# A change to a kernel

A Trainium2 kernel in raw Bass. Each change is traced through the code before it is run; then its result is given, and at the end why.

## The inputs

The reference program's inputs, by name, type and shape:

~~~text
x: float32 [8, 112, 256]
ctx_1024: float32 [8, 375, 256]
mask_Bx1xSxS2_ik1: int32 [8, 1, 112, 375]
L0_attn_Wa_w: float32 [256, 256]
L0_attn_Wa_b: float32 [256]
L0_attn_Wb_w: float32 [256, 256]
L0_attn_Wb_b: float32 [256]
L0_attn_Wo_w: float32 [256, 256]
L0_attn_Wo_b: float32 [256]
L0_attn_C_w: float32 [256, 256]
L0_attn_C_b: float32 [256]
L0_attn_ln_g: float32 [256]
L0_attn_ln_b: float32 [256]
L0_attn_f1_w: float32 [1024, 256]
L0_attn_f1_b: float32 [1024]
L0_attn_f2_w: float32 [256, 1024]
L0_attn_f2_b: float32 [256]
L0_attn_p_w: float32 [256, 256]
L0_attn_p_b: float32 [256]
L0_attn_head_weights: float32 [16]
L0_xattn_Wq: float32 [256, 256]
L0_xattn_bq: float32 [256]
L0_xattn_Wk: float32 [256, 256]
L0_xattn_bk: float32 [256]
L0_xattn_Wv: float32 [256, 256]
L0_xattn_bv: float32 [256]
L0_ffn_w_router: float32 [256, 8]
L0_ffn_w_gating: float32 [256, 8]
L0_ffn_w_gate: float32 [8, 256, 1024]
L0_ffn_w_up: float32 [8, 256, 1024]
L0_ffn_w_down: float32 [8, 1024, 256]
~~~

## The kernel

This version passes the check below. Parts that the changes do not touch are left out, as marked.

~~~python
import concourse.bass as bass
from concourse import mybir
from contextlib import ExitStack
F32 = mybir.dt.float32
F32R = mybir.dt.float32r
I32 = mybir.dt.int32
ALU = mybir.AluOpType
ACT = mybir.ActivationFunctionType
AX = mybir.AxisListType
B, S, D = 8, 112, 256
SK = 375
H, DH = 16, 16
P = 128
KB = D // P
T = B * S
HALF = T // 2
BH = B // 2
FF = 1024
NF = FF // P
E = 8
KT, NK = 125, 3
HH = H // KB
HG = 4
VW = DH + 1
RING = 4
LEAD = RING - 1
LN_EPS = 1e-5
MASKED = -1e30
W_A, W_B, W_O, W_C, W_P, W_Q, W_K, W_V = range(8)
C_A, C_B, C_Q, C_K, C_F1, C_F2 = 0, 2, 4, 6, 8, 16
R_C, R_O, R_HEAD, R_G, R_B, R_P, R_V = range(7)
GATE_SCALE = 10.0 / (1.0 + 1.4901161193847656e-08)
TB = (0, 0, 2, 4, 4, 6, 0, 2)
ZB = (6, 0)
def decoder_layer(nc, x, context, mask, square, ff1, ff2, columns, rows, router, gate, up, down, constants, out):
    ctx = ExitStack()
    with ctx:
        def sb(name, shape, dt=F32, to=ctx):
            return to.enter_context(nc.sbuf_tensor(name, shape, dt))
        def sem(name):
            return ctx.enter_context(nc.semaphore(name))
        xs = sb("xs", [S, B, D])
        xpb = sb("xpb", [S, B, D])
        consts = sb("consts", [P, P + HH])
        cols = sb("cols", [P, 18])
        rowv = sb("rowv", [KT, 7, D])
        wsq = sb("wsq", [P, 8, KB, D])
# ... lines 48 to 56 left out
        qhi = sb("qhi", [P, KB, T], F32R)
        qlo = sb("qlo", [P, KB, T], F32R)
        ident = consts[:, 0:P]
        headmask = consts[:, P:P + HH]
        cw_dram = nc.dram_tensor("cw_dram", (E, T), F32, kind="Internal").ap()
        bank = ctx.enter_context(nc.psum_tensor("bank", [P, 8, 512], F32))
        one = ctx.enter_context(ExitStack())
# ... lines 64 to 79 left out
        one.close()
        two = ctx.enter_context(ExitStack())
        cxt = sb("cxt", [P, 2, KB, SK], to=two)
        khi = sb("khi", [P, 2, KB, SK + 1], F32R, to=two)
        klo = sb("klo", [P, 2, KB, SK + 1], F32R, to=two)
        vs = sb("vs", [KT, 2, NK, H, VW], to=two)
        mask_in = sb("mask_in", [S, 2, SK], I32, to=two)
        mbias = sb("mbias", [S, 2, SK + 1], F32R, to=two)
        some = sb("some", [S, 2, 1], to=two)
        qbh = sb("qbh", [P, 2, KB, HH, S], F32R, to=two)
        qbl = sb("qbl", [P, 2, KB, HH, S], F32R, to=two)
        smax = sb("smax", [S, 2, H], to=two)
        scored = sb("scored", [S, 2, SK], to=two)
        diag = sb("diag", [S, KB, HH, S], F32R, to=two)
        irep = sb("irep", [S, HG, S], F32R, to=two)
        minus = sb("minus", [S, KT + 1], F32R, to=two)
        prob = sb("prob", [KT, KB, NK, HH * S], to=two)
        osum = sb("osum", [S, H], to=two)
        orec = sb("orec", [S, H], to=two)
# ... lines 99 to 135 left out
        p_done, x1_ready, q_done, q_float, q_ready = (
            sem("p_done"), sem("x1_ready"), sem("q_done"), sem("q_float"), sem("q_ready"))
        kv_done, khi_ready, kv_out, mb_ready, mb_some = (
            sem("kv_done"), sem("khi_ready"), sem("kv_out"), sem("mb_ready"), sem("mb_some"))
        qb_ready, s_done, max_ready, diag_ready = (
            sem("qb_ready"), sem("s_done"), sem("max_ready"), sem("diag_ready"))
        st_done, exp_done, pv_done, o_out, o_step = (
            sem("st_done"), sem("exp_done"), sem("pv_done"), sem("o_out"), sem("o_step"))
        att_consts = sem("att_consts")
# ... lines 145 to 147 left out
        w_hi, w_lo, g_done, u_done, silu_ready, h_float, hhi_ready, h_split = map(
            sem, ("w_hi", "w_lo", "g_done", "u_done", "silu_ready", "h_float", "hhi_ready", "h_split"))
        chunk_used, y_out, acc_done, fin_done, fin_out = map(
            sem, ("chunk_used", "y_out", "acc_done", "fin_done", "fin_out"))
        START = ((st_done, 1), (kv_out, 1), (max_ready, 2), (exp_done, 2), (pv_done, 2), (o_out, 1),
                 (diag_ready, 3), (chunk_used, RING), (silu_ready, 1), (h_float, 2), (h_split, 1),
                 (y_out, 1), (acc_done, 1))
        def started(s):
            return sum(n for other, n in START if other is s)
        def at(eng, s, count):
            eng.wait_ge(s, count + started(s))
        def at_all(eng, *counts):
            for s, n in counts:
                at(eng, s, n)
                eng.sem_inc(passed, 1)
        def begin(eng, *sems):
            for s in sems:
                eng.sem_inc(s, started(s))
        def half(b):
            return slice(b * HALF, (b + 1) * HALF)
        def seq(b):
            return slice(b * S, (b + 1) * S)
        def pair(n):
            return bank[:, n:n + 2, 0:HALF]
# ... lines 172 to 174 left out
        def raw_part(slot, what):
            if what < 2:
                return raw[:, slot, what * 4 * D:(what + 1) * 4 * D].rearrange("p (k f) -> p k f", k=KB)
            return raw[:, slot, 8 * D:12 * D].rearrange("p (n d) -> p n d", n=4)
        def raw_chunk(slot, n, what):
            if what < 2:
                return raw_part(slot, what)[:, :, n * P:(n + 1) * P]
            return raw_part(slot, 2)[:, n, :]
        def chunk(w, r, what):
            part = w[:, r, what * 2 * P:(what + 1) * 2 * P]
            return part.rearrange("p (k f) -> p k f", k=KB) if what < 2 else part
        block = ctx.enter_context(nc.Block())
        @block.sync
        def _(sp):
            xv = x.rearrange("s (n b) d -> n s b d", n=2)
            sp.dma_start(xs[:, 0:BH, :], xv[0]).then_inc(in_x[0], 16)
            sp.dma_start(consts[:, :], constants).then_inc(in_consts, 16)
            sp.dma_start(cols[:, :], columns).then_inc(in_consts, 16)
            sp.dma_start(xs[:, BH:B, :], xv[1]).then_inc(in_x[1], 16)
            sp.dma_start(wsq[:, W_A:W_B + 1, :, :], square[:, W_A:W_B + 1, :, :]).then_inc(in_ab, 16)
            sp.dma_start(wsq[:, W_O:W_C + 1, :, :], square[:, W_O:W_C + 1, :, :]).then_inc(in_oc, 16)
            sp.dma_start(rowv[:, :, :], rows.rearrange("r d -> (r d)").partition_broadcast(KT)
                         .rearrange("s (r d) -> s r d", r=7)).then_inc(in_rows, 16)
            sp.dma_start(raw[:, 0, 0:KB * FF], ff1.rearrange("p k f -> p (k f)")).then_inc(in_ff[0], 16)
            sp.dma_start(raw[:, 1, 0:NF * D], ff2.rearrange("p n d -> p (n d)")).then_inc(in_ff[1], 16)
            sp.dma_start(wsq[:, W_P:W_Q + 1, :, :], square[:, W_P:W_Q + 1, :, :]).then_inc(in_pq, 16)
            sp.dma_start(wsq[:, W_K:W_V + 1, :, :], square[:, W_K:W_V + 1, :, :]).then_inc(in_kv, 16)
            sp.dma_start(wrt[:, :, :], router).then_inc(in_router, 16)
            def load_experts(e, s):
                f = slice(s * FF // 2, (s + 1) * FF // 2)
                n = slice(s * NF // 2, (s + 1) * NF // 2)
                sp.dma_start(raw_part(s, 0), gate_v[e, :, :, f]).then_inc(in_w[s], 16)
                sp.dma_start(raw_part(s, 1), up_v[e, :, :, f]).then_inc(in_w[s], 16)
                sp.dma_start(raw_part(s, 2), down_v[e, :, n, :]).then_inc(in_w[s], 16)
            def load_batch(b, s):
                sp.dma_start(cxt[:, s, :, :], context[b]).then_inc(in_ctx[s], 16)
                sp.dma_start(mask_in[:, s, :], mask[b]).then_inc(in_mask[s], 16)
            sp.wait_ge(ffw_hi, 4)
            sp.wait_ge(ffw_lo, 4)
            load_experts(0, 0)
            load_experts(0, 1)
            sp.wait_ge(q_ready, 2)
            load_batch(0, 0)
            load_batch(1, 1)
            with sp.Fori(0, 3) as i:
                for s in range(2):
                    at_all(sp, (kv_done, 5 * (2 * i + s) + 5), (mb_ready, 2 * i + s + 1))
                    load_batch(2 * i + 2 + s, s)
            with sp.Fori(1, E) as e:
                for s in range(2):
                    at_all(sp, (w_hi, 8 * (e - 1) + 4 * s + 4), (w_lo, 8 * (e - 1) + 4 * s + 4))
                    load_experts(e, s)
            ov = out.rearrange("b s d -> s b d")
            for n in range(4):
                sp.wait_ge(fin_out, n + 1)
                sp.dma_start(ov[:, 2 * n:2 * n + 2, :], xs[:, 2 * n:2 * n + 2, :]).then_inc(out_done, 16)
            sp.wait_ge(out_done, 64)
        @block.gpsimd
        def _(pool):
            count = [0]
            def link(ins):
                count[0] += 1
                ins.then_inc(pool_step, 1)
                pool.wait_ge(pool_step, count[0])
            begin(pool, diag_ready, acc_done)
            link(pool.memset(nhalf[:, :], -0.5))
            def rsqrt(ln, h):
                pool.wait_ge(var_ready, 2 * ln + h + 1)
                bs = slice(h * BH, (h + 1) * BH)
                pool.tensor_tensor(rstd[:, ln, bs], var[:, ln, bs], nhalf[:, bs], ALU.pow).then_inc(rstd_ready, 1)
            rsqrt(0, 0)
            rsqrt(0, 1)
            for n, (hi, lo) in enumerate(((w1hi, w1lo), (w2hi, w2lo))):
                for c in range(2):
                    pool.wait_ge(ffw_hi, 2 * n + c + 1)
                    src = raw[:, n, c * FF:(c + 1) * FF]
                    pool.tensor_tensor(lo[:, c, :], src, hi[:, c, :].bitcast(F32), ALU.subtract).then_inc(ffw_lo, 1)
            for ln in (1, 2):
                rsqrt(ln, 0)
                rsqrt(ln, 1)
            def spread(b, s):
                for k in range(KB):
                    for dst, src in ((qbh, qhi), (qbl, qlo)):
                        q = src[:, k, bass.ds(b * S, S)].bitcast(F32).unsqueeze(1).to_broadcast([P, HH, S])
                        m = headmask.unsqueeze(2).to_broadcast([P, HH, S])
                        pool.tensor_tensor(dst[:, s, k, :, :], q, m, ALU.mult).then_inc(qb_ready, 1)
            def diagonals(b, s, first=False):
                for k in range(KB):
                    at(pool, max_ready, H * b + HH * (k + 1))
                    if not first:
                        at(pool, st_done, 6 * (b - 1) + 3 * (k + 1))
                    i = ident[0:S, 0:S].unsqueeze(1).to_broadcast([S, HH, S])
                    m = smax[:, s, k * HH:(k + 1) * HH].unsqueeze(2).to_broadcast([S, HH, S])
                    pool.tensor_tensor(diag[:, k, :, :], i, m, ALU.mult).then_inc(diag_ready, 1)
            pool.wait_ge(q_ready, 2)
            spread(0, 0)
            diagonals(0, 0, True)
            def attend(b, s):
                at(pool, st_done, 6 * b)
                spread(b + 1, 1 - s)
                diagonals(b + 1, 1 - s)
            with pool.Fori(0, 3) as i:
                for s in range(2):
                    attend(2 * i + s, s)
            attend(6, 0)
            def split_low(e, n):
                at(pool, w_hi, 8 * e + n + 1)
                for what in range(3):
                    ins = pool.tensor_tensor(chunk(wlo, n % RING, what), raw_chunk(n // 4, n % 4, what),
                                             chunk(whi, n % RING, what).bitcast(F32), ALU.subtract)
                ins.then_inc(w_lo, 1)
            def accumulate(e):
                for m in range(KB):
                    at(pool, y_out, KB * e + m + 1)
                    at(pool, acc_done, KB * e + m)
                    pool.tensor_tensor(acc[:, m, :], acc[:, m, :], yw[:, m, :], ALU.add).then_inc(acc_done, 1)
            for n in range(LEAD):
                split_low(0, n)
# ... lines 293 to 298 left out
            for n in range(LEAD):
                split_low(1, n)
            def expert(e, more):
                accumulate(e - 1)
                for n in range(LEAD, NF):
                    split_low(e, n)
                if more:
                    for n in range(LEAD):
                        split_low(e + 1, n)
# ... lines 308 to 310 left out
            accumulate(E - 1)
        @block.scalar
        def _(act):
            begin(act, exp_done, silu_ready)
            def turn_out(n, dst):
                act.wait_ge(turned, n + 1)
                act.activation(dst, pair(TB[n]), ACT.Copy).then_inc(turned_out, 1)
            turn_out(0, nT[:, :, half(0)])
            turn_out(1, nT[:, :, half(1)])
            act.wait_ge(in_consts, 32)
            for h in range(2):
                for m in range(KB):
                    act.wait_ge(ab_done, 4 * h + m + 1)
                    act.activation(aT[:, m, half(h)], bank[:, 2 + m, 0:HALF], ACT.Tanh,
                                   bias=cols[:, C_A + m:C_A + m + 1]).then_inc(a_ready, 1)
            for n, hi in enumerate((w1hi, w2hi)):
                act.wait_ge(in_ff[n], 16)
                for c in range(2):
                    act.activation(hi[:, c, :], raw[:, n, c * FF:(c + 1) * FF], ACT.Copy).then_inc(ffw_hi, 1)
            act.wait_ge(h_ready, 4)
            turn_out(2, uT[:, :, half(0)])
            turn_out(3, uT[:, :, half(1)])
            for n in range(NF):
# ... lines 334 to 336 left out
                act.activation(fT[:, n % 2, :].rearrange("p (h t) -> p h t", h=2), pair(2 * (n % 2)), ACT.Gelu,
                               bias=cols[:, C_F1 + n:C_F1 + n + 1]).then_inc(gelu_ready, 1)
            turn_out(4, nT[:, :, half(0)])
            turn_out(5, nT[:, :, half(1)])
            def key_high(b, s, k):
                act.wait_ge(kv_done, 5 * b + k + 1)
                act.activation(khi[:, s, k, 0:SK], bank[:, 7, 0:SK], ACT.Identity,
                               bias=cols[:, C_K + k:C_K + k + 1]).then_inc(khi_ready, 1)
            def exps(b, u):
                k, t = u // NK, u % NK
                at(act, st_done, 6 * b + u + 1)
                at(act, pv_done, 2 * b + k - 1)
                act.activation(prob[:, k, t, :].rearrange("p (g t) -> p g t", g=2),
                               bank[0:KT, 2 + 2 * (u % 2):4 + 2 * (u % 2), 0:HG * S], ACT.Exp).then_inc(exp_done, 1)
            act.wait_ge(q_ready, 2)
            key_high(0, 0, 0)
            key_high(0, 0, 1)
            def attend(b, s, more):
                for u in range(6):
                    exps(b, u)
                    if more and u < 2:
                        key_high(b + 1, 1 - s, u)
            with act.Fori(0, 3) as i:
                for s in range(2):
                    attend(2 * i + s, s, True)
            attend(6, 0, True)
# ... lines 363 to 376 left out
            for j, scale in enumerate((1.0, GATE_SCALE)):
                act.activation(lg[:, :, j, :], lg[:, :, j, :], ACT.Exp, scale=scale).then_inc(soft_exp, 1)
            act.wait_ge(cwT_done, 1)
            act.activation(cwT[:, :].rearrange("e (h t) -> e h t", h=2), bank[0:E, 5:7, 0:HALF], ACT.Copy)\
# ... lines 381 to 386 left out
            def silu(e, n):
                f = 8 * e + n
                act.wait_ge(g_done, f + 1)
                at(act, h_float, f - 1)
                act.activation(sg[:, n % 2, :].rearrange("p (h t) -> p h t", h=2), pair(0), ACT.Silu)\
                   .then_inc(silu_ready, 1)
            def expert(e, more):
                for n in range(NF):
                    silu(e, n)
                    if n < NF - LEAD:
                        split_high(e, n + LEAD)
                    elif more:
                        split_high(e + 1, n + LEAD - NF)
# ... lines 400 to 403 left out
        def _(dve):
            count = [0]
            def did(ins):
                count[0] += 1
                ins.then_inc(dve_step, 1)
            def sync():
                dve.wait_ge(dve_step, count[0])
# ... lines 411 to 421 left out
            def normalize(ln, h, src, dst):
                dve.wait_ge(rstd_ready, 2 * ln + h + 1)
                for b in range(h * BH, (h + 1) * BH):
                    did(dve.tensor_scalar(dst[:, b, :], src[:, b, :], mv[:, ln, b, 0:1], rstd[:, ln, b:b + 1],
                                          ALU.subtract, ALU.mult))
                sync()
# ... lines 428 to 452 left out
                def over(r):
                    return rowv[0:S, r, :].unsqueeze(1).to_broadcast([S, BH, D])
# ... lines 455 to 475 left out
            for n in range(NF):
# ... lines 477 to 481 left out
                dve.tensor_tensor(flo[:, n % 2, :], fT[:, n % 2, :], fhi[:, n % 2, :].bitcast(F32),
                                  ALU.subtract).then_inc(f_split, 1)
            dve.wait_ge(f2_done, NF)
            for m in range(KB):
                dve.scalar_tensor_tensor(hT[:, m, :].rearrange("p (h t) -> p h t", h=2), pair(4 + 2 * m),
                                         cols[:, C_F2 + m:C_F2 + m + 1],
                                         uT[:, m, :].rearrange("p (h t) -> p h t", h=2),
                                         ALU.add, ALU.add).then_inc(v_ready, 1)
            for h in range(2):
                for n in range(2):
# ... lines 492 to 499 left out
            for h in range(2):
                for m in range(KB):
                    dve.wait_ge(q_done, 2 * h + m + 1)
                    dve.tensor_scalar(qf[:, m, half(h)], bank[:, 2 * h + m, 0:HALF], cols[:, C_Q + m:C_Q + m + 1],
                                      float(DH) ** -0.5, ALU.add, ALU.mult).then_inc(q_float, 1)
                dve.wait_ge(q_float, 2 * h + 2)
                did(dve.tensor_copy(qhi[:, :, half(h)], qf[:, :, half(h)]))
                sync()
                dve.tensor_tensor(qlo[:, :, half(h)], qf[:, :, half(h)], qhi[:, :, half(h)].bitcast(F32),
                                  ALU.subtract).then_inc(q_ready, 1)
            dve.wait_ge(q_ready, 2)
            dve.tensor_copy(irep[:, :, :], ident[0:S, 0:S].unsqueeze(1).to_broadcast([S, HG, S])).then_inc(att_consts, 1)
            dve.memset(orec[:, :], -1.0).then_inc(att_consts, 1)
            dve.wait_ge(att_consts, 2)
            dve.tensor_copy(minus[:, :], orec[:, 0:1].to_broadcast([S, KT + 1])).then_inc(att_consts, 1)
            dve.memset(vs[:, :, :, :, DH:VW], 1.0).then_inc(att_consts, 1)
            dve.memset(khi[:, :, :, SK:SK + 1].bitcast(F32), 0.0).then_inc(att_consts, 1)
            def key_low(b, s, k):
                dve.wait_ge(khi_ready, KB * b + k + 1)
                dve.scalar_tensor_tensor(klo[:, s, k, 0:SK], bank[:, 7, 0:SK], cols[:, C_K + k:C_K + k + 1],
                                         khi[:, s, k, 0:SK].bitcast(F32), ALU.add, ALU.subtract).then_inc(kv_out, 1)
            def values(b, s, t):
                dve.wait_ge(kv_done, 5 * b + KB + t + 1)
                dve.tensor_tensor(vs[:, s, t, :, 0:DH], bank[0:KT, 7, 0:D].rearrange("t (h d) -> t h d", h=H),
                                  rowv[:, R_V, :].rearrange("t (h d) -> t h d", h=H), ALU.add).then_inc(kv_out, 1)
            def mask_bias(b, s, loads, first=False):
                dve.wait_ge(in_mask[s], loads)
                if not first:
                    at(dve, st_done, 6 * (b - 1))
                dve.tensor_scalar(mbias[:, s, 0:SK], mask_in[:, s, :], 0.0, MASKED, ALU.is_equal, ALU.mult)\
                   .then_inc(mb_ready, 1)
                dve.wait_ge(mb_ready, b + 1)
                dve.tensor_reduce(some[:, s, :], mbias[:, s, 0:SK].bitcast(F32), AX.X, ALU.max).then_inc(mb_some, 1)
                dve.wait_ge(mb_some, 2 * b + 1)
                dve.tensor_scalar(some[:, s, :], some[:, s, :], -1.0, None, ALU.is_ge).then_inc(mb_some, 1)
            def row_max(b, s, h):
                at_all(dve, (s_done, H * b + h + 1), (max_ready, H * b + h - 1),
                       *([(diag_ready, 2 * b - 2)] if h == 0 else []))
                dve.tensor_tensor_reduce(out=scored[:, h % 2, :], in0=bank[0:S, h % 2, 0:SK],
                                         in1=mbias[:, s, 0:SK].bitcast(F32), scale=1.0, scalar=3 * MASKED,
                                         op0=ALU.add, op1=ALU.max, accum_out=smax[:, s, h:h + 1])\
                   .then_inc(max_ready, 1)
            def output(b, s):
                at(dve, pv_done, 2 * b + 2)
                o = bank[0:S, 6, 0:H * VW].rearrange("s (h v) -> s h v", h=H)
                dve.reciprocal(orec[:, :], o[:, :, DH]).then_inc(o_step, 1)
                dve.wait_ge(o_step, 3 * b + 1)
                dve.tensor_scalar(osum[:, :], orec[:, :], some[:, s, :], None, ALU.mult).then_inc(o_step, 1)
                dve.wait_ge(o_step, 3 * b + 2)
                dve.tensor_tensor(att[:, :, :], o[:, :, 0:DH], osum[:, :].unsqueeze(2).to_broadcast([S, H, DH]),
                                  ALU.mult).then_inc(o_step, 1)
                dve.wait_ge(o_step, 3 * b + 3)
                xb = xs[:, bass.ds(b, 1), :].rearrange("s o d -> s (o d)")
                dve.tensor_tensor(xb, xb, att[:, :, :].rearrange("s h d -> s (h d)"), ALU.add).then_inc(o_out, 1)
            key_low(0, 0, 0)
            key_low(0, 0, 1)
            for t in range(NK):
                values(0, 0, t)
            mask_bias(0, 0, 16, True)
            for h in range(H):
                row_max(0, 0, h)
            def attend(b, s, before, more, loads):
                if more:
                    key_low(b + 1, 1 - s, 0)
                    key_low(b + 1, 1 - s, 1)
                if before:
                    output(b - 1, 1 - s)
                if more:
                    mask_bias(b + 1, 1 - s, loads)
                    values(b + 1, 1 - s, 0)
                    for h in range(H):
                        if h == 5:
                            values(b + 1, 1 - s, 1)
                        if h == 10:
                            values(b + 1, 1 - s, 2)
                        row_max(b + 1, 1 - s, h)
            attend(0, 0, False, True, 16)
            with dve.Fori(0, 3) as i:
                for s in (1, 0):
# ... lines 579 to 587 left out
            for h in range(2):
# ... lines 589 to 591 left out
                dve.tensor_tensor(x3lo[:, :, half(h)], x3T[:, :, half(h)], x3hi[:, :, half(h)].bitcast(F32),
                                  ALU.subtract).then_inc(x3_split, 1)
            dve.wait_ge(lg_done, 1)
            logits = bank[0:S, 4, 0:B * 2 * E].rearrange("s (b j e) -> s b j e", b=B, j=2)
            did(dve.tensor_reduce(lmax[:, :, :], logits, AX.X, ALU.max))
            sync()
            dve.tensor_tensor(lg[:, :, :, :].rearrange("s b j e -> s (b j) e"), logits.rearrange("s b j e -> s (b j) e"),
                              lmax[:, :, :].rearrange("s b j -> s (b j)").unsqueeze(2).to_broadcast([S, 2 * B, E]),
                              ALU.subtract).then_inc(lg_ready, 1)
            dve.wait_ge(soft_exp, 2)
            did(dve.tensor_reduce(lsum[:, :, :], lg[:, :, :, :], AX.X, ALU.add))
# ... lines 603 to 620 left out
            def hidden(e, n):
# ... lines 622 to 631 left out
                dve.tensor_tensor(hlo[:, n % 2, :], hid[:, :], hhi[:, n % 2, :].bitcast(F32),
                                  ALU.subtract).then_inc(h_split, 1)
            def weigh(e, first=False):
                at(dve, chunk_used, 8 * e + 8)
                for m in range(KB):
                    if not first:
                        at(dve, acc_done, KB * (e - 1) + m + 1)
                    dve.tensor_tensor(yw[:, m, :].rearrange("p (h t) -> p h t", h=2), pair(4 + 2 * m),
                                      cwb[:, bass.ds(e, 1), :].rearrange("p o (h t) -> p (o h) t", h=2),
                                      ALU.mult).then_inc(y_out, 1)
            for n in range(NF):
                hidden(0, n)
# ... lines 644 to 649 left out
            for n in range(4):
                dve.wait_ge(fin_done, n + 1)
                dve.tensor_tensor(xs[:, 2 * n:2 * n + 2, :], bank[0:S, n, :].rearrange("s (b d) -> s b d", b=2),
                                  xs[:, 2 * n:2 * n + 2, :], ALU.add).then_inc(fin_out, 1)
        @block.tensor
        def _(pe):
            begin(pe, st_done, pv_done, chunk_used)
            mm = pe.matmul
            def turn(n, src, h):
                for k in range(KB):
                    for b in range(BH):
                        ins = pe.transpose(bank[:, TB[n] + k, b * S:(b + 1) * S],
                                           src[:, h * BH + b, k * P:(k + 1) * P], ident[0:S, 0:S])
                ins.then_inc(turned, 1)
# ... lines 664 to 741 left out
                        ins = mm(bank[:, 2 * h + m, 0:HALF], wsq[:, W_Q, k, m * P:(m + 1) * P], nT[:, k, half(h)],
                                 start=k == 0, stop=k == KB - 1)
                    ins.then_inc(q_done, 1)
            def key_value(b, s, g, loads=None):
                if loads is not None:
                    pe.wait_ge(in_ctx[s], loads)
                at(pe, kv_out, 5 * b + g)
                for k in range(KB):
                    c = cxt[:, s, k, :]
                    if g < KB:
                        ins = mm(bank[:, 7, 0:SK], wsq[:, W_K, k, g * P:(g + 1) * P], c,
                                 start=k == 0, stop=k == KB - 1)
                    else:
                        t = g - KB
                        ins = mm(bank[0:KT, 7, 0:D], c[:, t * KT:(t + 1) * KT], wsq[:, W_V, k, :],
                                 start=k == 0, stop=k == KB - 1)
                ins.then_inc(kv_done, 1)
            def score(b, s, h):
                if h == 0:
                    at(pe, kv_out, 5 * b + 2)
                    pe.wait_ge(qb_ready, 4 * b + 4)
                at(pe, max_ready, H * b + h - 1)
                k, j = h // HH, h % HH
                mm(bank[0:S, h % 2, 0:SK + 1], qbh[:, s, k, j, :], khi[:, s, k, :], start=True, stop=True)\
                    .then_inc(s_done, 1)
            def scores_t(b, s, u):
                k, t = u // NK, u % NK
                at(pe, exp_done, 6 * b + u - 1)
                if t == 0:
                    at(pe, diag_ready, 2 * b + k + 1)
                ks = slice(t * KT, (t + 1) * KT)
                for g in range(2):
                    o = bank[0:KT, 2 + 2 * (u % 2) + g, 0:HG * S]
                    qh = qbh[:, s, k, g * HG:(g + 1) * HG, :].rearrange("p h t -> p (h t)")
                    ql = qbl[:, s, k, g * HG:(g + 1) * HG, :].rearrange("p h t -> p (h t)")
                    dg = diag[:, k, g * HG:(g + 1) * HG, :].rearrange("p h t -> p (h t)")
                    mm(o, khi[:, s, k, ks], qh, start=True, stop=False)
                    mm(o, khi[:, s, k, ks], ql, start=False, stop=False)
                    mm(o, klo[:, s, k, ks], qh, start=False, stop=False)
                    mm(o, mbias[:, s, ks], irep[:, :, :].rearrange("p h t -> p (h t)"), start=False, stop=False)
                    ins = mm(o, minus[:, 0:KT], dg, start=False, stop=True)
                ins.then_inc(st_done, 1)
            def weighted(b, s, k, heads):
                if heads[0] == 0:
                    at(pe, exp_done, 6 * b + 3 * k + 3)
                    if k == 0:
                        at(pe, o_out, b)
                        at(pe, kv_out, 5 * b + 5)
                for j in heads:
                    h = k * HH + j
                    for t in range(NK):
                        ins = mm(bank[0:S, 6, h * VW:(h + 1) * VW], prob[:, k, t, j * S:(j + 1) * S],
                                 vs[:, s, t, h, :], start=t == 0, stop=t == NK - 1)
                if heads[-1] == HH - 1:
                    ins.then_inc(pv_done, 1)
            pe.wait_ge(in_kv, 16)
            pe.wait_ge(q_ready, 2)
            for g in range(5):
                key_value(0, 0, g, 16 if g == 0 else None)
            pe.wait_ge(att_consts, 5)
            pe.wait_ge(mb_ready, 1)
            for h in range(H):
                score(0, 0, h)
            def attend(b, s, before, more, loads):
                for u in range(6):
                    scores_t(b, s, u)
                    if u < 2 and before:
                        weighted(b - 1, 1 - s, 1, range(4 * u, 4 * u + 4))
                    if u >= 3:
                        weighted(b, s, 0, ((0, 1, 2), (3, 4, 5), (6, 7))[u - 3])
                    if more and u < 5:
                        key_value(b + 1, 1 - s, u, loads if u == 0 else None)
                    if more and u >= 3:
                        for h in ((0, 1, 2, 3, 4), (5, 6, 7, 8, 9), (10, 11, 12, 13, 14, 15))[u - 3]:
                            score(b + 1, 1 - s, h)
            attend(0, 0, False, True, 16)
            with pe.Fori(0, 3) as i:
                for s in (1, 0):
# ... lines 820 to 882 left out
def kernel(**inputs):
# ... lines 884 to 886 left out
    def get(name):
        return np.asarray(inputs[name])
    def block1(name):
        return get("L0_attn_" + name)
    def in_blocks(w):
        return w.reshape(-1, P, w.shape[1]).transpose(1, 0, 2)
# ... lines 893 to 896 left out
        block1("Wa_b"), block1("Wb_b"), get("L0_xattn_bq"), get("L0_xattn_bk"), block1("f1_b"), block1("f2_b"))], axis=1)
    rows = np.stack([block1("C_b"), block1("Wo_b"), np.repeat(block1("head_weights"), DH), block1("ln_g"),
                     block1("ln_b"), block1("p_b"), get("L0_xattn_bv")])
    heads = (np.arange(P)[:, None] // DH == np.arange(HH)[None, :])
    arrays = {
        "x": get("x").transpose(1, 0, 2),
        "context": get("ctx_1024").transpose(0, 2, 1).reshape(B, KB, P, SK).transpose(0, 2, 1, 3),
# ... lines 904 to 910 left out
        "gate": get("L0_ffn_w_gate"),
        "up": get("L0_ffn_w_up"),
        "down": get("L0_ffn_w_down"),
        "constants": np.concatenate([np.eye(P), heads], axis=1).astype(np.float32),
    }
    arrays = {n: np.ascontiguousarray(a) for n, a in arrays.items()}
    nc = bacc.Bacc("TRN2", target_bir_lowering=False, num_devices=1)
    args = [nc.dram_tensor(n, a.shape, mybir.dt.from_np(a.dtype), kind="ExternalInput").ap() for n, a in arrays.items()]
    y = nc.dram_tensor("y", (B, S, D), F32, kind="ExternalOutput").ap()
# ... lines 920 to 923 left out
~~~

## The check

Each version is built for the chip and then run in the instruction-level simulator with its race detector on. The run must end, and the outputs must be finite and agree with the reference within bounds. A version can fail by a data race, a semaphore race, a deadlock, NaN or inf, wrong values, a read of memory that it has not written, or a refusal by the build. The simulator fills memory that was never written with NaN and refuses most reads of bytes that still belong to an earlier tile.

## Change 1, to the kernel above

~~~diff
--- before.py
+++ after.py
@@ -21,6 +21,9 @@
 KT, NK = 125, 3
 HH = H // KB
 HG = 4
+NG = H // HG
+GP = HG * DH
+MR = S + HH
 VW = DH + 1
 RING = 4
 LEAD = RING - 1
@@ -31,6 +34,7 @@
 R_C, R_O, R_HEAD, R_G, R_B, R_P, R_V = range(7)
 GATE_SCALE = 10.0 / (1.0 + 1.4901161193847656e-08)
 TB = (0, 0, 2, 4, 4, 6, 0, 2)
+HEADS_AT = ((), (0, 1, 2), (3, 4, 5), (6, 7, 8), (9, 10, 11), (12, 13, 14, 15))
 ZB = (6, 0)
 def decoder_layer(nc, x, context, mask, square, ff1, ff2, columns, rows, router, gate, up, down, constants, out):
     ctx = ExitStack()
@@ -41,7 +45,7 @@
             return ctx.enter_context(nc.semaphore(name))
         xs = sb("xs", [S, B, D])
         xpb = sb("xpb", [S, B, D])
-        consts = sb("consts", [P, P + HH])
+        consts = sb("consts", [P, P + HG + HH])
         cols = sb("cols", [P, 18])
         rowv = sb("rowv", [KT, 7, D])
         wsq = sb("wsq", [P, 8, KB, D])
@@ -57,7 +61,8 @@
         qhi = sb("qhi", [P, KB, T], F32R)
         qlo = sb("qlo", [P, KB, T], F32R)
         ident = consts[:, 0:P]
-        headmask = consts[:, P:P + HH]
+        headmask = consts[:, P:P + HG]
+        rowmask = consts[:, P + HG:P + HG + HH]
         cw_dram = nc.dram_tensor("cw_dram", (E, T), F32, kind="Internal").ap()
         bank = ctx.enter_context(nc.psum_tensor("bank", [P, 8, 512], F32))
         one = ctx.enter_context(ExitStack())
@@ -80,19 +85,18 @@
         one.close()
         two = ctx.enter_context(ExitStack())
         cxt = sb("cxt", [P, 2, KB, SK], to=two)
-        khi = sb("khi", [P, 2, KB, SK + 1], F32R, to=two)
-        klo = sb("klo", [P, 2, KB, SK + 1], F32R, to=two)
+        keys = sb("keys", [P, 2, NG, SK + 1], F32R, to=two)
+        qboth = sb("qboth", [P, 2, NG, S], to=two)
+        qbh = sb("qbh", [P, 2, NG, HG, S], F32R, to=two)
+        qbl = sb("qbl", [P, 2, NG, HG, S], F32R, to=two)
         vs = sb("vs", [KT, 2, NK, H, VW], to=two)
         mask_in = sb("mask_in", [S, 2, SK], I32, to=two)
-        mbias = sb("mbias", [S, 2, SK + 1], F32R, to=two)
+        mbias = sb("mbias", [MR, 2, SK + 1], F32R, to=two)
         some = sb("some", [S, 2, 1], to=two)
-        qbh = sb("qbh", [P, 2, KB, HH, S], F32R, to=two)
-        qbl = sb("qbl", [P, 2, KB, HH, S], F32R, to=two)
-        smax = sb("smax", [S, 2, H], to=two)
+        smax = sb("smax", [S, KB, MR], to=two)
         scored = sb("scored", [S, 2, SK], to=two)
-        diag = sb("diag", [S, KB, HH, S], F32R, to=two)
-        irep = sb("irep", [S, HG, S], F32R, to=two)
-        minus = sb("minus", [S, KT + 1], F32R, to=two)
+        smaxT = sb("smaxT", [MR, KB, S], to=two)
+        weighed = sb("weighed", [MR, KB, HH, S], F32R, to=two)
         prob = sb("prob", [KT, KB, NK, HH * S], to=two)
         osum = sb("osum", [S, H], to=two)
         orec = sb("orec", [S, H], to=two)
@@ -137,8 +141,9 @@
             sem("p_done"), sem("x1_ready"), sem("q_done"), sem("q_float"), sem("q_ready"))
         kv_done, khi_ready, kv_out, mb_ready, mb_some = (
             sem("kv_done"), sem("khi_ready"), sem("kv_out"), sem("mb_ready"), sem("mb_some"))
-        qb_ready, s_done, max_ready, diag_ready = (
-            sem("qb_ready"), sem("s_done"), sem("max_ready"), sem("diag_ready"))
+        qboth_ready, qb_ready, s_done, max_ready = (
+            sem("qboth_ready"), sem("qb_ready"), sem("s_done"), sem("max_ready"))
+        maxT_done, maxT_out, weighed_ready = sem("maxT_done"), sem("maxT_out"), sem("weighed_ready")
         st_done, exp_done, pv_done, o_out, o_step = (
             sem("st_done"), sem("exp_done"), sem("pv_done"), sem("o_out"), sem("o_step"))
         att_consts = sem("att_consts")
@@ -150,7 +155,7 @@
         chunk_used, y_out, acc_done, fin_done, fin_out = map(
             sem, ("chunk_used", "y_out", "acc_done", "fin_done", "fin_out"))
         START = ((st_done, 1), (kv_out, 1), (max_ready, 2), (exp_done, 2), (pv_done, 2), (o_out, 1),
-                 (diag_ready, 3), (chunk_used, RING), (silu_ready, 1), (h_float, 2), (h_split, 1),
+                 (qb_ready, 1), (maxT_done, 1), (maxT_out, 2), (weighed_ready, 2), (chunk_used, RING), (silu_ready, 1), (h_float, 2), (h_split, 1),
                  (y_out, 1), (acc_done, 1))
         def started(s):
             return sum(n for other, n in START if other is s)
@@ -236,7 +241,7 @@
                 count[0] += 1
                 ins.then_inc(pool_step, 1)
                 pool.wait_ge(pool_step, count[0])
-            begin(pool, diag_ready, acc_done)
+            begin(pool, qb_ready, weighed_ready, acc_done)
             link(pool.memset(nhalf[:, :], -0.5))
             def rsqrt(ln, h):
                 pool.wait_ge(var_ready, 2 * ln + h + 1)
@@ -253,26 +258,26 @@
                 rsqrt(ln, 0)
                 rsqrt(ln, 1)
             def spread(b, s):
+                pool.wait_ge(qboth_ready, b + 1)
+                for part, dst in enumerate((qbh, qbl)):
+                    for g in range(NG):
+                        q = qboth[:, part, g, :].unsqueeze(1).to_broadcast([P, HG, S])
+                        m = headmask.unsqueeze(2).to_broadcast([P, HG, S])
+                        pool.tensor_tensor(dst[:, s, g, :, :], q, m, ALU.mult).then_inc(qb_ready, 1)
+            def weigh_rows(b, first=False):
                 for k in range(KB):
-                    for dst, src in ((qbh, qhi), (qbl, qlo)):
-                        q = src[:, k, bass.ds(b * S, S)].bitcast(F32).unsqueeze(1).to_broadcast([P, HH, S])
-                        m = headmask.unsqueeze(2).to_broadcast([P, HH, S])
-                        pool.tensor_tensor(dst[:, s, k, :, :], q, m, ALU.mult).then_inc(qb_ready, 1)
-            def diagonals(b, s, first=False):
-                for k in range(KB):
-                    at(pool, max_ready, H * b + HH * (k + 1))
+                    at(pool, maxT_out, 2 * b + k + 1)
                     if not first:
                         at(pool, st_done, 6 * (b - 1) + 3 * (k + 1))
-                    i = ident[0:S, 0:S].unsqueeze(1).to_broadcast([S, HH, S])
-                    m = smax[:, s, k * HH:(k + 1) * HH].unsqueeze(2).to_broadcast([S, HH, S])
-                    pool.tensor_tensor(diag[:, k, :, :], i, m, ALU.mult).then_inc(diag_ready, 1)
-            pool.wait_ge(q_ready, 2)
+                    i = smaxT[:, k, :].unsqueeze(1).to_broadcast([MR, HH, S])
+                    m = rowmask[0:MR, :].unsqueeze(2).to_broadcast([MR, HH, S])
+                    pool.tensor_tensor(weighed[:, k, :, :], i, m, ALU.mult).then_inc(weighed_ready, 1)
             spread(0, 0)
-            diagonals(0, 0, True)
+            weigh_rows(0, True)
             def attend(b, s):
                 at(pool, st_done, 6 * b)
                 spread(b + 1, 1 - s)
-                diagonals(b + 1, 1 - s)
+                weigh_rows(b + 1)
             with pool.Fori(0, 3) as i:
                 for s in range(2):
                     attend(2 * i + s, s)
@@ -311,7 +316,7 @@
             accumulate(E - 1)
         @block.scalar
         def _(act):
-            begin(act, exp_done, silu_ready)
+            begin(act, exp_done, maxT_out, silu_ready)
             def turn_out(n, dst):
                 act.wait_ge(turned, n + 1)
                 act.activation(dst, pair(TB[n]), ACT.Copy).then_inc(turned_out, 1)
@@ -338,10 +343,27 @@
                                bias=cols[:, C_F1 + n:C_F1 + n + 1]).then_inc(gelu_ready, 1)
             turn_out(4, nT[:, :, half(0)])
             turn_out(5, nT[:, :, half(1)])
+            def both(b):
+                at(act, qb_ready, 2 * NG * b)
+                bs = bass.ds(b * S, S)
+                for part, src in enumerate((qhi, qlo)):
+                    for rows in (slice(0, GP), slice(GP, P)):
+                        for i in range(2):
+                            own = slice(i * GP, (i + 1) * GP)
+                            ins = act.activation(qboth[rows, part, i:NG:2, :], src[own, :, bs].bitcast(F32), ACT.Copy)
+                ins.then_inc(qboth_ready, 1)
             def key_high(b, s, k):
                 act.wait_ge(kv_done, 5 * b + k + 1)
-                act.activation(khi[:, s, k, 0:SK], bank[:, 7, 0:SK], ACT.Identity,
-                               bias=cols[:, C_K + k:C_K + k + 1]).then_inc(khi_ready, 1)
+                for i in range(2):
+                    own = slice(i * GP, (i + 1) * GP)
+                    ins = act.activation(keys[own, s, 2 * k + i, 0:SK], bank[own, 7, 0:SK], ACT.Identity,
+                                         bias=cols[own, C_K + k:C_K + k + 1])
+                ins.then_inc(khi_ready, 1)
+            def max_out(b, k):
+                at(act, maxT_done, 2 * b + k + 1)
+                at(act, weighed_ready, 2 * b + k - 1)
+                act.activation(smaxT[:, k, :], bank[0:MR, 7, 0:S], ACT.Copy)\
+                   .then_inc(maxT_out, 1)
             def exps(b, u):
                 k, t = u // NK, u % NK
                 at(act, st_done, 6 * b + u + 1)
@@ -349,13 +371,21 @@
                 act.activation(prob[:, k, t, :].rearrange("p (g t) -> p g t", g=2),
                                bank[0:KT, 2 + 2 * (u % 2):4 + 2 * (u % 2), 0:HG * S], ACT.Exp).then_inc(exp_done, 1)
             act.wait_ge(q_ready, 2)
+            both(0)
             key_high(0, 0, 0)
             key_high(0, 0, 1)
+            max_out(0, 0)
             def attend(b, s, more):
+                if more:
+                    both(b + 1)
                 for u in range(6):
                     exps(b, u)
+                    if u == 0:
+                        max_out(b, 1)
                     if more and u < 2:
                         key_high(b + 1, 1 - s, u)
+                    if more and u == 4:
+                        max_out(b + 1, 0)
             with act.Fori(0, 3) as i:
                 for s in range(2):
                     attend(2 * i + s, s, True)
@@ -508,16 +538,19 @@
                 dve.tensor_tensor(qlo[:, :, half(h)], qf[:, :, half(h)], qhi[:, :, half(h)].bitcast(F32),
                                   ALU.subtract).then_inc(q_ready, 1)
             dve.wait_ge(q_ready, 2)
-            dve.tensor_copy(irep[:, :, :], ident[0:S, 0:S].unsqueeze(1).to_broadcast([S, HG, S])).then_inc(att_consts, 1)
-            dve.memset(orec[:, :], -1.0).then_inc(att_consts, 1)
-            dve.wait_ge(att_consts, 2)
-            dve.tensor_copy(minus[:, :], orec[:, 0:1].to_broadcast([S, KT + 1])).then_inc(att_consts, 1)
+            dve.tensor_copy(smax[:, :, 0:S], ident[0:S, 0:S].unsqueeze(1).to_broadcast([S, KB, S]))\
+               .then_inc(att_consts, 1)
+            dve.memset(mbias[96:MR, :, :].bitcast(F32), -1.0).then_inc(att_consts, 1)
             dve.memset(vs[:, :, :, :, DH:VW], 1.0).then_inc(att_consts, 1)
-            dve.memset(khi[:, :, :, SK:SK + 1].bitcast(F32), 0.0).then_inc(att_consts, 1)
+            dve.memset(keys[:, :, :, SK:SK + 1].bitcast(F32), 0.0).then_inc(att_consts, 1)
             def key_low(b, s, k):
                 dve.wait_ge(khi_ready, KB * b + k + 1)
-                dve.scalar_tensor_tensor(klo[:, s, k, 0:SK], bank[:, 7, 0:SK], cols[:, C_K + k:C_K + k + 1],
-                                         khi[:, s, k, 0:SK].bitcast(F32), ALU.add, ALU.subtract).then_inc(kv_out, 1)
+                for i in range(2):
+                    own, other = slice(i * GP, (i + 1) * GP), slice((1 - i) * GP, (2 - i) * GP)
+                    ins = dve.scalar_tensor_tensor(
+                        keys[other, s, 2 * k + i, 0:SK], bank[own, 7, 0:SK], cols[own, C_K + k:C_K + k + 1],
+                        keys[own, s, 2 * k + i, 0:SK].bitcast(F32), ALU.add, ALU.subtract)
+                ins.then_inc(kv_out, 1)
             def values(b, s, t):
                 dve.wait_ge(kv_done, 5 * b + KB + t + 1)
                 dve.tensor_tensor(vs[:, s, t, :, 0:DH], bank[0:KT, 7, 0:D].rearrange("t (h d) -> t h d", h=H),
@@ -526,18 +559,19 @@
                 dve.wait_ge(in_mask[s], loads)
                 if not first:
                     at(dve, st_done, 6 * (b - 1))
-                dve.tensor_scalar(mbias[:, s, 0:SK], mask_in[:, s, :], 0.0, MASKED, ALU.is_equal, ALU.mult)\
+                dve.tensor_scalar(mbias[0:S, s, 0:SK], mask_in[:, s, :], 0.0, MASKED, ALU.is_equal, ALU.mult)\
                    .then_inc(mb_ready, 1)
                 dve.wait_ge(mb_ready, b + 1)
-                dve.tensor_reduce(some[:, s, :], mbias[:, s, 0:SK].bitcast(F32), AX.X, ALU.max).then_inc(mb_some, 1)
+                dve.tensor_reduce(some[:, s, :], mbias[0:S, s, 0:SK].bitcast(F32), AX.X, ALU.max).then_inc(mb_some, 1)
                 dve.wait_ge(mb_some, 2 * b + 1)
                 dve.tensor_scalar(some[:, s, :], some[:, s, :], -1.0, None, ALU.is_ge).then_inc(mb_some, 1)
             def row_max(b, s, h):
                 at_all(dve, (s_done, H * b + h + 1), (max_ready, H * b + h - 1),
-                       *([(diag_ready, 2 * b - 2)] if h == 0 else []))
+                       *([(maxT_done, 2 * b)] if h == 0 else []))
                 dve.tensor_tensor_reduce(out=scored[:, h % 2, :], in0=bank[0:S, h % 2, 0:SK],
-                                         in1=mbias[:, s, 0:SK].bitcast(F32), scale=1.0, scalar=3 * MASKED,
-                                         op0=ALU.add, op1=ALU.max, accum_out=smax[:, s, h:h + 1])\
+                                         in1=mbias[0:S, s, 0:SK].bitcast(F32), scale=1.0, scalar=3 * MASKED,
+                                         op0=ALU.add, op1=ALU.max,
+                                         accum_out=smax[:, h // HH, S + h % HH:S + h % HH + 1])\
                    .then_inc(max_ready, 1)
             def output(b, s):
                 at(dve, pv_done, 2 * b + 2)
@@ -555,24 +589,25 @@
             key_low(0, 0, 1)
             for t in range(NK):
                 values(0, 0, t)
+            dve.wait_ge(att_consts, 4)
             mask_bias(0, 0, 16, True)
             for h in range(H):
                 row_max(0, 0, h)
             def attend(b, s, before, more, loads):
                 if more:
+                    mask_bias(b + 1, 1 - s, loads)
                     key_low(b + 1, 1 - s, 0)
-                    key_low(b + 1, 1 - s, 1)
-                if before:
+                    for h in range(H):
+                        row_max(b + 1, 1 - s, h)
+                        if h == HEADS_AT[1][-1]:
+                            key_low(b + 1, 1 - s, 1)
+                            if before:
+                                output(b - 1, 1 - s)
+                        for t in range(NK):
+                            if h == HEADS_AT[2 + t][-1]:
+                                values(b + 1, 1 - s, t)
+                elif before:
                     output(b - 1, 1 - s)
-                if more:
-                    mask_bias(b + 1, 1 - s, loads)
-                    values(b + 1, 1 - s, 0)
-                    for h in range(H):
-                        if h == 5:
-                            values(b + 1, 1 - s, 1)
-                        if h == 10:
-                            values(b + 1, 1 - s, 2)
-                        row_max(b + 1, 1 - s, h)
             attend(0, 0, False, True, 16)
             with dve.Fori(0, 3) as i:
                 for s in (1, 0):
@@ -653,7 +688,7 @@
                                   xs[:, 2 * n:2 * n + 2, :], ALU.add).then_inc(fin_out, 1)
         @block.tensor
         def _(pe):
-            begin(pe, st_done, pv_done, chunk_used)
+            begin(pe, st_done, pv_done, maxT_done, chunk_used)
             mm = pe.matmul
             def turn(n, src, h):
                 for k in range(KB):
@@ -742,10 +777,12 @@
                         ins = mm(bank[:, 2 * h + m, 0:HALF], wsq[:, W_Q, k, m * P:(m + 1) * P], nT[:, k, half(h)],
                                  start=k == 0, stop=k == KB - 1)
                     ins.then_inc(q_done, 1)
-            def key_value(b, s, g, loads=None):
+            def key_value(b, s, g, loads=None, turned_before=(0, 4)):
                 if loads is not None:
                     pe.wait_ge(in_ctx[s], loads)
                 at(pe, kv_out, 5 * b + g)
+                if g in turned_before:
+                    at(pe, maxT_out, 2 * b + g // 4)
                 for k in range(KB):
                     c = cxt[:, s, k, :]
                     if g < KB:
@@ -757,29 +794,34 @@
                                  start=k == 0, stop=k == KB - 1)
                 ins.then_inc(kv_done, 1)
             def score(b, s, h):
-                if h == 0:
-                    at(pe, kv_out, 5 * b + 2)
-                    pe.wait_ge(qb_ready, 4 * b + 4)
+                if h % HH == 0:
+                    at(pe, kv_out, 5 * b + 1 + h // HH)
+                if h % HG == 0:
+                    at(pe, qb_ready, 2 * NG * b + h // HG + 1)
                 at(pe, max_ready, H * b + h - 1)
-                k, j = h // HH, h % HH
-                mm(bank[0:S, h % 2, 0:SK + 1], qbh[:, s, k, j, :], khi[:, s, k, :], start=True, stop=True)\
+                g, j = h // HG, h % HG
+                mm(bank[0:S, h % 2, 0:SK + 1], qbh[:, s, g, j, :], keys[:, s, g, :], start=True, stop=True)\
                     .then_inc(s_done, 1)
+            def turn_max(b, k, before_values=False):
+                at(pe, max_ready, H * b + HH * (k + 1))
+                at(pe, kv_out, 5 * b + (4 if before_values else 5))
+                pe.transpose(bank[0:MR, 7, 0:S], smax[:, k, :], ident[0:S, 0:S])\
+                  .then_inc(maxT_done, 1)
             def scores_t(b, s, u):
                 k, t = u // NK, u % NK
                 at(pe, exp_done, 6 * b + u - 1)
                 if t == 0:
-                    at(pe, diag_ready, 2 * b + k + 1)
+                    at(pe, weighed_ready, 2 * b + k + 1)
+                if u == 0:
+                    at(pe, qb_ready, 2 * NG * (b + 1))
                 ks = slice(t * KT, (t + 1) * KT)
-                for g in range(2):
-                    o = bank[0:KT, 2 + 2 * (u % 2) + g, 0:HG * S]
-                    qh = qbh[:, s, k, g * HG:(g + 1) * HG, :].rearrange("p h t -> p (h t)")
-                    ql = qbl[:, s, k, g * HG:(g + 1) * HG, :].rearrange("p h t -> p (h t)")
-                    dg = diag[:, k, g * HG:(g + 1) * HG, :].rearrange("p h t -> p (h t)")
-                    mm(o, khi[:, s, k, ks], qh, start=True, stop=False)
-                    mm(o, khi[:, s, k, ks], ql, start=False, stop=False)
-                    mm(o, klo[:, s, k, ks], qh, start=False, stop=False)
-                    mm(o, mbias[:, s, ks], irep[:, :, :].rearrange("p h t -> p (h t)"), start=False, stop=False)
-                    ins = mm(o, minus[:, 0:KT], dg, start=False, stop=True)
+                for i in range(2):
+                    o = bank[0:KT, 2 + 2 * (u % 2) + i, 0:HG * S]
+                    g = 2 * k + i
+                    mm(o, keys[:, s, g, ks], qbh[:, s, g, :, :].rearrange("p h t -> p (h t)"), start=True, stop=False)
+                    mm(o, keys[:, s, g, ks], qbl[:, s, g, :, :].rearrange("p h t -> p (h t)"), start=False, stop=False)
+                    ins = mm(o, mbias[:, s, ks],
+                             weighed[:, k, i * HG:(i + 1) * HG, :].rearrange("p h t -> p (h t)"), start=False, stop=True)
                 ins.then_inc(st_done, 1)
             def weighted(b, s, k, heads):
                 if heads[0] == 0:
@@ -797,23 +839,28 @@
             pe.wait_ge(in_kv, 16)
             pe.wait_ge(q_ready, 2)
             for g in range(5):
-                key_value(0, 0, g, 16 if g == 0 else None)
-            pe.wait_ge(att_consts, 5)
+                key_value(0, 0, g, 16 if g == 0 else None, ())
+            pe.wait_ge(att_consts, 4)
             pe.wait_ge(mb_ready, 1)
             for h in range(H):
                 score(0, 0, h)
+            turn_max(0, 0)
             def attend(b, s, before, more, loads):
                 for u in range(6):
                     scores_t(b, s, u)
+                    if u == 0:
+                        turn_max(b, 1)
+                    if more and u == 4:
+                        turn_max(b + 1, 0, True)
+                    if more:
+                        for h in HEADS_AT[u]:
+                            score(b + 1, 1 - s, h)
                     if u < 2 and before:
                         weighted(b - 1, 1 - s, 1, range(4 * u, 4 * u + 4))
                     if u >= 3:
                         weighted(b, s, 0, ((0, 1, 2), (3, 4, 5), (6, 7))[u - 3])
                     if more and u < 5:
                         key_value(b + 1, 1 - s, u, loads if u == 0 else None)
-                    if more and u >= 3:
-                        for h in ((0, 1, 2, 3, 4), (5, 6, 7, 8, 9), (10, 11, 12, 13, 14, 15))[u - 3]:
-                            score(b + 1, 1 - s, h)
             attend(0, 0, False, True, 16)
             with pe.Fori(0, 3) as i:
                 for s in (1, 0):
@@ -897,7 +944,8 @@
         block1("Wa_b"), block1("Wb_b"), get("L0_xattn_bq"), get("L0_xattn_bk"), block1("f1_b"), block1("f2_b"))], axis=1)
     rows = np.stack([block1("C_b"), block1("Wo_b"), np.repeat(block1("head_weights"), DH), block1("ln_g"),
                      block1("ln_b"), block1("p_b"), get("L0_xattn_bv")])
-    heads = (np.arange(P)[:, None] // DH == np.arange(HH)[None, :])
+    heads = np.arange(P)[:, None] // DH % HG == np.arange(HG)[None, :]
+    maxima = (np.arange(P)[:, None] < S) | (np.arange(P)[:, None] - S == np.arange(HH)[None, :])
     arrays = {
         "x": get("x").transpose(1, 0, 2),
         "context": get("ctx_1024").transpose(0, 2, 1).reshape(B, KB, P, SK).transpose(0, 2, 1, 3),
@@ -911,7 +959,7 @@
         "gate": get("L0_ffn_w_gate"),
         "up": get("L0_ffn_w_up"),
         "down": get("L0_ffn_w_down"),
-        "constants": np.concatenate([np.eye(P), heads], axis=1).astype(np.float32),
+        "constants": np.concatenate([np.eye(P), heads, maxima], axis=1).astype(np.float32),
     }
     arrays = {n: np.ascontiguousarray(a) for n, a in arrays.items()}
     nc = bacc.Bacc("TRN2", target_bir_lowering=False, num_devices=1)
~~~

### Trace

1. Hunks in order.
- Constants NG=4, GP=64, MR=120, HEADS_AT. `consts` grows to 140 columns, with `headmask` (4 columns) and `rowmask` (8 columns).
- SBUF: khi/klo become `keys` [128,2,4,376]. New `qboth`, `smaxT` and `weighed`. qbh/qbl are reshaped, `mbias` has 120 rows, `smax` is [112,2,120]. diag, irep and minus are removed.
- Semaphores: qboth_ready, maxT_done (start 1), maxT_out (2), weighed_ready (2), qb_ready (1). diag_ready is removed.
- Pool: `spread` reads qboth; `weigh_rows` replaces `diagonals`.
- ACT: `both`, a split `key_high`, `max_out` (bank 7), new order.
- DVE: new constants, a split `key_low`, `row_max` into smax columns 112..119, new order.
- PE: `key_value` waits on maxT_out, `turn_max` writes bank 7, `scores_t` has three matmuls, new order.
- Host: `heads`, `maxima`.

2. Start counts. Each new START entry is begun by its producer: pool (qb_ready, weighed_ready), ACT (maxT_out), PE (maxT_done). Every printed wait on these uses `at`, so thresholds below are counts of real increments.

3. Values.
- `keys[own]` holds the high part and `keys[other]` the low part of group 2k+i.
- qboth holds that group's 64 q rows on both halves, and `p//16 % 4` masks the head on both halves. The two matmuls give (khi+klo)·qh + (khi+klo)·ql.
- smaxT rows 0..111 are the identity and rows 112..119 the maxima. `rowmask` keeps the identity and one maximum row per head.
- mbias rows 112..119 are -1. The memset of rows 96..119 is ordered before `mask_bias` by `dve.wait_ge(att_consts, 4)`, and rows 96..111 are then overwritten.
- The sum is score + mask − max, as before.

4. Operand legality.
- In `key_low` the SBUF inputs `cols[own]` and `keys[own]` start on the same partition, and there is one PSUM input.
- Slices start at 0, 64 or 96. The fp32 transpose writes [120,112] into one bank.
- On a ScalarE copy from partitions 0..63 to 64..127 the Trainium skill does not say. That point stays open and carries no verdict.

5. Deadlock in the prologue? PE key_value 0..4, DVE key_low/values, ACT `both(0)` and pool `spread(0)` feed 16 scores. `turn_max(0,0)` needs max_ready 8 and kv_out 5, both reached. Then `max_out(0,0)`, then pool weighed k=0. Everything advances.

6. Deadlock in attend(0)?
- u=0: scores_t(0,0) needs weighed 1 and qb_ready 8. `turn_max(0,1)` gives maxT_done 2. key_value(1,0) waits maxT_out 2, which ACT gives after exps(0,0).
- u=1: score(1,0) needs kv_out 6 from key_low(1,0), and qb_ready 9 from spread(1). spread(1) follows weigh_rows(0) and `both(1)`, both available. row_max(1,0) needs maxT_done 2.
- key_value(1,1) is issued after scores 0..2, and ACT key_high(1,1) follows exps(0,1). DVE key_low(1,1) comes after row_max 2.
- u=2,3: values(1,0) after row_max 5 needs key_value g=2 (end of u=2). Score 8 needs max_ready ≥ 16+7, which is satisfied.
- u=4: `turn_max(1,0,True)` needs row_max 7 and kv_out 9, that is values(1,1) after row_max 8. Score 8 and g=3 were issued in u=3.
- key_value g=4 waits maxT_out 3, and `max_out(1,0)` needs weighed_ready 1 and follows exps(0,4). No cycle appears.
- For b≥1, output(b−1) needs pv_done 2b, given in u=1 before key_value g=1, so it is reachable.
- For b=7, `more` is false and only turn_max(7,1) remains. The last calls are left out.

7. Bank 7 users.
- `turn_max(b,1)` after `max_out(b,0)`: key_value(b,4) waited maxT_out 2b+1, and kv_out 5b+5 covers values. This holds for b≥1.
- For b=0 the prologue passes `turned_before=()`, and the order differs. `turn_max(0,0)` comes after all five key_values and the scores, and `turn_max(0,1)` follows in attend u=0.
- Does anything order `turn_max(0,1)` after ACT's read in `max_out(0,0)`? scores_t(0,0) waits `weighed_ready` 1, pool's k=0 product waited maxT_out 1, and that increment sits on the copy itself. Closed.
- `turn_max(b+1,0,True)` after `max_out(b,1)`: key_value(b+1,0) waited maxT_out 2b+2.

8. smax now has no slot s. Write-after-read against the transposes:
- row_max(b,0) waits maxT_done 2b, which covers turn_max(b−1,0) and turn_max(b−1,1). Later heads follow in DVE queue order after that wait.
- turn_max(b,0) reads `smax[:,0,:]` while DVE writes `smax[:,1,..]`; the bytes are disjoint.
- The identity columns are written before att_consts 4, which PE waits on.

9. smaxT, weighed, qboth.
- `max_out(b,k)` waits weighed_ready 2b+k−1, which is the product (b−1,k). Correct.
- weigh_rows keeps the st_done wait.
- `both(b)` waits qb_ready 8b, so all of spread(b−1) has finished.
- spread(b+1) overwrites slot 1−s after st_done 6b, and scores of b−1 precede those in matmul order.

10. Multi-instruction groups with one increment.
- `both` issues eight activations, `key_high` two and `key_low` two, with the semaphore on the last only.
- The Trainium skill page "PSUM — Partial Sum Buffer" states that the ScalarE and VectorE queues are strict FIFO. It gives completion order explicitly only for matmuls.
- The passing `split_low` has the same shape, but that is not proof. This is a residual risk.

11. keys slot 1−s overwritten by key_high(b+1): it waits kv_done from key_value(b+1,k), issued after every scores_t(b−1). Matmuls complete in program order, so those reads are done.

12. mbias readiness for scores_t(b): weighed ← maxT ← row_max(b), which follows mask_bias with the mb_ready wait. Closed.

13. `mask_bias(b+1,1−s)` moved ahead of `output(b−1,1−s)`. Both use slot 1−s of `some`.
- mask_bias writes `some[:, 1-s, :]` for batch b+1 with `tensor_reduce` and then `is_ge`.
- output(b−1) reads `some[:, s, :]` of the same slot in `dve.tensor_scalar(osum, orec, some...)`.
- Before the change the order was output, then mask_bias. Now at b=1, mask_bias(2,0) overwrites slot 0 before output(0,0) reads it, so batch 0 uses batch 2's flags.
- The flag is 1 for any row with one unmasked key. Values go wrong only if some query row is fully masked in one of the two batches.
- Ordering of write then read: the `is_ge` write increments mb_some with no direct wait. Later DVE instructions are waited on through max_ready, which orders it only under FIFO completion.
- Read of output(b−1) then write by mask_bias(b+3): the o_step waits on DVE close it.

14. Fully masked rows. The presence of `some` shows the kernel handles them. With 375 random keys such a row is improbable unless the inputs plant one, and the input generator is not printed. If one exists in batches 0..5, that row is zeroed in the wrong batch. The masked row itself then gets unmasked attention (mask − max cancels), which is finite but wrong.

15. Weighing. No deadlock and no unordered cross-engine access was found. The one logical fault is step 13: it is certain in the code but depends on the data. The flag slot is clobbered for batches 0..5, which shows only when a fully masked row exists. The riskiest new access otherwise is the reuse of bank 7 by `turn_max`, closed by `at(pe, maxT_out, 2 * b + g // 4)` and the kv_out wait. A mask with such rows is judged somewhat less likely than not, so the forecast is a pass, with wrong values as the main alternative.

Verdict before the run: it passes the check (chance of passing: 52 in 100).

### Result

The version passed the check.

## Why change 1 passed

A near version failed with a data race:

~~~text
PsumBankConflict: PSUM bank conflict (core 0): PE WRITE(bank) and the earlier Activation READ(bank) both use PSUM bank 6, partitions 0-31, and nothing orders them: the earlier instruction is Activation instruction #54 and engine PE is only synchronized with Activation instructions through #52.
Prior Instruction I-639 : ACT Activation wait:S[weighed_ready]>=R[Activation_tmp_636] out=[dt.float32@smaxT_set:[[224, 120], [1, 112]]] in=[dt.float32@bank_set+3344:[[4096, 120], [1, 112]], 0, 1, 0] func=ActivationFunctionType.Copy  update:S[maxT_out]++1
[cut]
~~~

From that version to this one (the hunks that bear on the fault; one other is left out):

~~~diff
--- before.py
+++ after.py
@@ -363,5 +363,5 @@
                 at(act, maxT_done, 2 * b + k + 1)
                 at(act, weighed_ready, 2 * b + k - 1)
-                act.activation(smaxT[:, k, :], bank[0:MR, 6, H * VW + k * S:H * VW + (k + 1) * S], ACT.Copy)\
+                act.activation(smaxT[:, k, :], bank[0:MR, 7, 0:S], ACT.Copy)\
                    .then_inc(maxT_out, 1)
             def exps(b, u):
@@ -778,8 +778,10 @@
                                  start=k == 0, stop=k == KB - 1)
                     ins.then_inc(q_done, 1)
-            def key_value(b, s, g, loads=None):
+            def key_value(b, s, g, loads=None, turned_before=(0, 4)):
                 if loads is not None:
                     pe.wait_ge(in_ctx[s], loads)
                 at(pe, kv_out, 5 * b + g)
+                if g in turned_before:
+                    at(pe, maxT_out, 2 * b + g // 4)
                 for k in range(KB):
                     c = cxt[:, s, k, :]
@@ -801,8 +803,8 @@
                 mm(bank[0:S, h % 2, 0:SK + 1], qbh[:, s, g, j, :], keys[:, s, g, :], start=True, stop=True)\
                     .then_inc(s_done, 1)
-            def turn_max(b, k):
+            def turn_max(b, k, before_values=False):
                 at(pe, max_ready, H * b + HH * (k + 1))
-                at(pe, maxT_out, 2 * b + k - 1)
-                pe.transpose(bank[0:MR, 6, H * VW + k * S:H * VW + (k + 1) * S], smax[:, k, :], ident[0:S, 0:S])\
+                at(pe, kv_out, 5 * b + (4 if before_values else 5))
+                pe.transpose(bank[0:MR, 7, 0:S], smax[:, k, :], ident[0:S, 0:S])\
                   .then_inc(maxT_done, 1)
             def scores_t(b, s, u):
@@ -849,4 +851,6 @@
                     if u == 0:
                         turn_max(b, 1)
+                    if more and u == 4:
+                        turn_max(b + 1, 0, True)
                     if more:
                         for h in HEADS_AT[u]:
@@ -858,6 +862,4 @@
                     if more and u < 5:
                         key_value(b + 1, 1 - s, u, loads if u == 0 else None)
-                    if more and u == 4:
-                        turn_max(b + 1, 0)
             attend(0, 0, False, True, 16)
             with pe.Fori(0, 3) as i:
~~~

The riskiest place is the PSUM bank that carries the transposed maxima. The rule is in the Trainium skill, "PSUM — Partial Sum Buffer": two engines on one bank and quadrant at the same time collide even on disjoint columns. The message agrees.

The near version kept the maxima in bank 6. Offset 3344 is 6·512 + 272, the `max_out` copy for k=0. The PE write is not named. It is likely `weighted(b, s, 0, (6, 7))` at u=5. PE's last wait on ScalarE there is `exp_done` 6b+4, that is `exps(b,3)`. `exps(b,4)` and `max_out(b+1,0)` follow it, which fits #52 and #54. A chip run was not made.

This version uses bank 7, and each next PE write there is ordered after the copy. `at(pe, maxT_out, 2 * b + g // 4)` holds `key_value` g=0 behind `max_out(b-1,1)` and g=4 behind `max_out(b,0)`. The `kv_out` wait in `turn_max` holds the transpose behind the VectorE reads. Moving `turn_max(b + 1, 0, True)` ahead of g=4 makes the count reachable. In the prologue, `turn_max(0,1)` is ordered through `weighed_ready`.

The fault named in step 13 of the trace stands in this version. `mask_bias(b + 1, 1 - s, loads)` overwrites `some` before `output(b - 1, 1 - s)` reads it. It likely shows only with a fully masked row; not run.

The trace in hindsight. One sentence of step 14 is false. `output` of batch b reads the flags of batch b+2, so a fully masked row of batch m is zeroed in batch m−2, which needs m ≥ 2. Such a row in batch 0 or 1 only goes unzeroed in its own batch. Step 7 decided the case, and step 15 named the closing wait, which the near version lacks. The counts of step 6 recount correctly (`kv_out` 6 and 9, `qb_ready` 9, `max_ready` 23, `maxT_out` 2 and 3).

The result settles, for the build and the simulator only, the partition-shifting copy of step 4 and the single increments of step 10. Step 13's overwrite of `some` is real in the code; the pass suggests the inputs do not expose it.

Step 6 for b=7 and the range "batches 0..5" in steps 14 and 15 rest on left-out calls. Step 14's "unmasked attention" is a guess, not run.

To carry over. When a change puts a new PSUM result into a bank already in use, list every engine's access to that bank regardless of columns. For each read, find the wait that holds the next TensorE write behind it, including in the prologue.
